# A change to a kernel

A Trainium2 kernel in raw Bass. Each change is traced through the code before it is run; then its result is given, and at the end why.

## The inputs

From the reference program:

~~~python
kernel_name = 'mk_cond_seq_d1_seqx_r4_7206e9'
~~~

The reference program's inputs, by name, type and shape:

~~~text
x: float32 [16, 256, 256]
cond_1024: float32 [16, 256]
L0_cond_W_ada: float32 [256, 256]
L0_cond_b_ada: float32 [256]
L0_cond_ln1_g: float32 [256]
L0_cond_ln1_b: float32 [256]
L0_cond_Wqkv: float32 [3072, 256]
L0_cond_qn_g: float32 [64]
L0_cond_qn_b: float32 [64]
L0_cond_kn_g: float32 [64]
L0_cond_kn_b: float32 [64]
L0_cond_Wout: float32 [256, 1024]
L0_cond_mlp_g: float32 [256]
L0_cond_mlp_b: float32 [256]
L0_cond_Wgate: float32 [8, 256]
L0_cond_fc1s: float32 [8, 1024, 256]
L0_cond_b1s: float32 [8, 1024]
L0_cond_fc2s: float32 [8, 256, 1024]
L0_cond_b2s: float32 [8, 256]
~~~

## The kernel

This version passes the check below. Parts that the changes do not touch are left out, as marked.

~~~python
import numpy as np
import concourse.bass as bass
from concourse import mybir
from contextlib import ExitStack
F32 = mybir.dt.float32
F32R = mybir.dt.float32r
BF16 = mybir.dt.bfloat16
I32 = mybir.dt.int32
U32 = mybir.dt.uint32
ALU = mybir.AluOpType
ACT = mybir.ActivationFunctionType
AX = mybir.AxisListType
P = 128
B, N, D = 16, 256, 256
H, HD = 16, 64
E, DD = 8, 1024
TOK = B * N
CAP = TOK // E
EPS = 1e-5
TT = N // P
DC = D // P
HC = DD // P
UNITS = H // 2
GU = UNITS // 2
GW = GU * 2 * HD
TILES = TOK // P
KT = CAP // P
ROW = D + E
BIG = 4096.0
BITS = 30
# ... lines 31 to 37 stand in the diff
def group_of(b, hp):
    return b * 2 + (3 if hp == 7 else 1 if hp in ODD_STEPS else 2)
def batch_slots(b):
    cur, nxt, prv = 0 <= b < B, b + 1 < B, 1 <= b <= B
# ... lines 42 to 47 left out
def make_counts():
# ... lines 49 to 53 left out
    for b in range(-1, B + 1):
        cur, nxt, prv = 0 <= b < B, b + 1 < B, 1 <= b <= B
        for hp, pos, name, who in batch_slots(b):
            key = (hp, pos)
            hit("slot", b, key)
            hit(who, b, key)
# ... lines 60 to 66 stand in the diff
            if live:
                hit(kind, b, 0)
# ... lines 69 to 75 left out
COUNTS = make_counts()
def through(kind, b, key):
    if isinstance(b, int):
        return COUNTS[kind, b, key]
    first, second = COUNTS[kind, FIRST_LOOPED, key], COUNTS[kind, FIRST_LOOPED + 1, key]
    step = second - first
    assert COUNTS[kind, LAST_LOOPED, key] == first + step * (LAST_LOOPED - FIRST_LOOPED)
    return b * step + (first - step * FIRST_LOOPED)
def bank_free(b, key):
# ... lines 85 to 87 left out
    who, count = COUNTS["free", bi, key]
    if isinstance(b, int):
        return who, count
    who1, c1 = COUNTS["free", bi + 1, key]
    who0, c0 = COUNTS["free", bi - 1, key]
    assert who0 == who1 == who and c1 - count == count - c0
# ... lines 94 to 99 stand in the diff
    def __call__(self, sem, count):
        if isinstance(count, int) and count <= 0:
            return
        self.eng.wait_ge(sem, count)
def over_batches(eng, batch):
    batch(-1, cur=False, nxt=True, prv=False)
    batch(0, cur=True, nxt=True, prv=False)
# ... lines 107 to 112 stand in the diff
    ctx = ExitStack()
    with ctx:
        place = [ctx]
        def sb(name, shape, dt=F32):
            return place[0].enter_context(nc.sbuf_tensor(name, shape, dt))
        def ps(name, shape):
            return ctx.enter_context(nc.psum_tensor(name, shape, F32))
        def sem(name):
            return ctx.enter_context(nc.semaphore(name))
        rows_dram = nc.dram_tensor("rows_dram", [TOK, ROW], F32, kind="Internal").ap()
        NV = vecs.shape[1]
        NCON = consts.shape[1]
        vec = sb("vec", [P, NV])
        con = sb("con", [P, NCON])
        LN1_G, LN1_B, B_ADA, MLP_G, MLP_B, GQ, BQ, GK, BK = 0, 2, 4, 6, 8, 10, 11, 12, 13
        ident = con[:, 0:P]
# ... lines 129 to 138 left out
        logit = sb("logit", [P, TILES, E])
        NH = 4 * GU * 2
        tok = sb("tok", [P, TT, D])
        xh2 = sb("xh2", [P, TT, D])
# ... lines 143 to 148 stand in the diff
        held_v = sb("held_v", [P, 1])
        mv = sb("mv", [P, 4, 2])
# ... lines 151 to 163 left out
        x_sb = sb("x_sb", [P, TT, D])
        xr_sb = sb("xr_sb", [P, TT, D])
        xh = sb("xh", [P, TT, D])
# ... lines 167 to 172 left out
        qn = [sb(f"qn{i}", [P, 4, GW]) for i in range(2)]
        ssum = sb("ssum", [P, NH])
# ... lines 175 to 177 left out
        qk_hi = [sb(f"qk_hi{i}", [P, 2 * N], F32R) for i in range(2)]
        qk_lo = [sb(f"qk_lo{i}", [P, 2 * N], F32R) for i in range(2)]
        m = [sb(f"m{i}", [P, 4], BF16) for i in range(2)]
        prob = [sb(f"prob{i}", [P, 2 * TT * N]) for i in range(2)]
# ... lines 182 to 188 stand in the diff
        o_lo = sb("o_lo", [P, UNITS, N], F32R)
        tokT = sb("tokT", [P, DC, N])
# ... lines 191 to 227 left out
        got = [sb(f"got{i}", [P, KT, ROW]) for i in range(2)]
        gT = sb("gT", [P, DC, CAP])
        gT_hi = sb("gT_hi", [P, DC, CAP], F32R)
        gT_lo = sb("gT_lo", [P, DC, CAP], F32R)
# ... lines 232 to 248 left out
        ch = [ps(f"ch{i}", [P, 512]) for i in range(2)]
        mx = ps("mx", [P, 1024])
        sc = ps("sc", [P, 1024])
        av = ps("av", [P, 512])
# ... lines 253 to 257 left out
        x_in = sem("x_in")
# ... lines 259 to 271 left out
        ones_ready = sem("ones_ready")
        qk_transposed = sem("qk_transposed")
        qk_evacuated = sem("qk_evacuated")
        hi_ready = sem("hi_ready")
        pre_scored = sem("pre_scored")
        max_ready = sem("max_ready")
# ... lines 278 to 287 stand in the diff
        wo_ready = sem("wo_ready")
        slot_filled = sem("slot_filled")
# ... lines 290 to 292 left out
        var_ready = sem("var_ready")
        log_var_done = sem("log_var_done")
        guess_ready = sem("guess_ready")
        rstd_ready = sem("rstd_ready")
# ... lines 297 to 307 stand in the diff
                self.eng, self.sem, self.base, self.n = eng, semaphore, base, 0
            def count(self):
# ... lines 310 to 314 left out
            def __call__(self, ins):
                self.n += 1
                ins.then_inc(self.sem, 1)
                self.eng.wait_ge(self.sem, self.count())
# ... lines 319 to 332 left out
        lists_spread = sem("lists_spread")
        index_ready = sem("index_ready")
# ... lines 335 to 340 stand in the diff
        b1_in = sem("b1_in")
        gT_lo_ready = sem("gT_lo_ready")
# ... lines 343 to 382 left out
        def next_pair(pair, par):
            return pair + 1 if par else pair
        def raw_w(par):
            return fcw[par][:, 0:W1], fcw[par][:, W1:W1 + W2]
        def flat(t):
            return t[:, :, :].rearrange("p a n -> p (a n)")
# ... lines 389 to 393 left out
        def phase23_sync(sp):
# ... lines 395 to 398 left out
            def load(e, par):
                src = experts[e] if isinstance(e, int) else experts[bass.ds(e, 1)].rearrange("o p n -> p (o n)")
                sp.dma_start(fcw[par][:, :], src[:, 0:W1 + W2]).then_inc(fc_in[par], 16)
            load(0, 0)
            load(1, 1)
            sp.dma_start(b1_sb[:, :, :], experts[:, :, W1 + W2:W1 + W2 + HC].rearrange("e p n -> p e n")).then_inc(b1_in, 16)
            sp.wait_ge(gates_ready, 1)
            sp.dma_start(rows_dram[:, D:ROW].rearrange("(t p) e -> p t e", p=P), gates[:, :, :]).then_inc(gates_out, 16)
            store_rows(sp, B)
            def expert(e, par):
                w_lo_wait(sp, 2, e)
                load(e + 2, par)
            expert(0, 0)
            expert(1, 1)
# ... lines 413 to 424 stand in the diff
            pool.wait_ge(tok_out, B * 16)
            def gather(e):
                par = e % 2
                if e >= 2:
                    pool.wait_ge(y_ready, (e - 1) * KT)
                for k in range(KT):
# ... lines 431 to 437 stand in the diff
                if e >= 1:
                    pool.wait_ge(scattered, 16 * KT * e)
                for k in range(KT):
                    pool.wait_ge(y_ready, e * KT + k + 1)
                    nc.gpsimd.indirect_dma_start(
                        out=out.rearrange("b n d -> (b n) d"),
                        out_offset=bass.IndirectOffsetOnAxis(ap=index[:, e * KT + k:e * KT + k + 1].bitcast(U32), axis=0),
                        in_=yout[e % 2][:, k, :], in_offset=None,
                        compute_op=ALU.add).then_inc(scattered, 16)
                if e + 2 < E:
                    gather(e + 2)
            pool.wait_ge(scattered, 16 * KT * E)
        def phase23_scalar(act, power_guess):
            act.wait_ge(logits_ready, 1)
            nc.scalar.activation(gates[:, :, :], gates[:, :, :], ACT.Exp).then_inc(exp_done, 1)
            def split_w1(pair, par):
                act.wait_ge(fc_in[par], (pair + 1) * 16)
                nc.scalar.activation(flat(w1_hi), raw_w(par)[0], ACT.Copy).then_inc(w1_hi_ready, 1)
# ... lines 456 to 464 stand in the diff
                                                   bias=vec[:, MLP_B + c:MLP_B + c + 1], scale=vec[:, MLP_G + c:MLP_G + c + 1])
                ins.then_inc(gT_ready, 1)
# ... lines 467 to 473 stand in the diff
                    act.wait_ge(fc1_done, e * HC + hc + 1)
                    if not (isinstance(e, int) and e == 0 and hc < 2):
                        act.wait_ge(y_split, e * HC + hc - 1)
                    b1 = (b1_sb[:, e, hc:hc + 1] if isinstance(e, int) else flat(b1_sb)[:, bass.ds(e * HC + hc, 1)])
                    nc.scalar.activation(yT[:, hc % 2, :], ch[hc % 2][:, :], ACT.Gelu_apprx_tanh, bias=b1).then_inc(gelu_done, 1)
# ... lines 479 to 483 left out
        def phase23_tensor(pe):
# ... lines 485 to 489 left out
            def totals(step):
                pe.wait_ge(counted_ready, step)
                nc.tensor.matmul(av[:, 0:3], same_b[:, :], cnt[:, :], start=True, stop=True).then_inc(totals_ready, 1)
# ... lines 493 to 499 left out
            nc.tensor.matmul(av[:, 4:8], same_expert, d4[:, :], start=False, stop=True).then_inc(firsts_ready, 1)
            pe.wait_ge(rank_ready, 1)
            for blk in range(2):
# ... lines 503 to 511 stand in the diff
            ins.then_inc(lists_ready, 1)
            pe.wait_ge(index_a_ready, 1)
            for h in range(2):
# ... lines 515 to 529 stand in the diff
                        pe.wait_ge(gelu_done, e * HC + hc - 1)
                    for c in range(DC):
                        cols = slice(hc * P, (hc + 1) * P)
                        ins = three_passes(ch[hc % 2][:, :], w1_hi[:, c, cols], w1_lo[:, c, cols], gT_hi[:, c, :], gT_lo[:, c, :],
# ... lines 534 to 540 stand in the diff
                    ins.then_inc(g_transposed, 1)
                pe.wait_ge(w2_hi_ready, e + 1)
                w_lo_wait(pe, 2, e)
                for k in range(KT):
                    if not (isinstance(e, int) and e == 0):
                        pe.wait_ge(fc2_read, (e - 1) * KT + k + 1)
# ... lines 547 to 554 left out
        def phase23_vector(dve, chain, last_rows):
# ... lines 556 to 642 left out
            dve.wait_ge(lists_spread, 1)
            V_.tensor_copy(index[:, :], pq[:, 0:E * KT]).then_inc(index_ready, 1)
# ... lines 645 to 652 stand in the diff
                    V_.tensor_copy(yT_hi[:, hc, :], yT[:, hc % 2, :]).then_inc(y_hi_ready, 1)
                    dve.wait_ge(y_hi_ready, e * HC + hc + 1)
                    low_part(yT_lo[:, hc, :], yT[:, hc % 2, :], yT_hi[:, hc, :], y_split)
                if not is_last(e):
# ... lines 657 to 663 stand in the diff
                for k in range(KT):
                    dve.wait_ge(fc2_done, e * KT + k + 1)
                    if k == 0 and not (isinstance(e, int) and e < 2):
                        dve.wait_ge(scattered, (e - 1) * (16 * KT))
                    b2 = b2_sb[:, e, :] if isinstance(e, int) else flat(b2_sb)[:, bass.ds(e * D, D)]
                    w = (got[par][:, k, D + e:D + e + 1] if isinstance(e, int) else got[par][:, k, bass.ds(e + D, 1)])
                    V_.tensor_tensor(ysum[:, k % 2, :], fc2_bank[k], b2, ALU.add).then_inc(fc2_read, 1)
# ... lines 671 to 688 stand in the diff
                           if not isinstance(b, int) else out[b - 1].rearrange("(t p) d -> p t d", p=P))
                    sp.dma_start(dst, tok[:, :, :]).then_inc(tok_out, 16)
                if cur:
                    src = (x[bass.ds(b, 1)].rearrange("o (t p) d -> p (o t) d", p=P)
                           if not isinstance(b, int) else x[b].rearrange("(t p) d -> p t d", p=P))
                    sp.dma_start(xr_sb[:, :, :], src).then_inc(xr_in, 16)
                if prv and not (isinstance(b, int) and b == B):
                    store_rows(sp, b)
            return batch
        @block.sync
        def _(sp):
            sp.dma_start(x_sb[:, :, :], x[0].rearrange("(t p) d -> p t d", p=P)).then_inc(x_in, 16)
# ... lines 701 to 704 left out
            for g in range(2):
                for c in range(DC):
                    src = w_qkvT[:, c, 0:2 * H * HD].rearrange("p (a g n) -> p g a n", a=2, g=2)[:, g, :, :]
                    sp.dma_start(raw_qk(g, c), src).then_inc(wqk_in[g][c], 16)
                if g == 0:
                    for c in range(DC):
                        sp.dma_start(raw_v(c), w_qkvT[:, c, 2 * H * HD:3 * H * HD]).then_inc(wv_in, 16)
            sp.dma_start(wo_sb[:, :, :], w_outT).then_inc(wsmall_in, 16)
            sp.dma_start(wg_sb[:, :, :], w_gateT).then_inc(wsmall_in, 16)
            over_batches(sp, sync_batch(sp))
            phase23_sync(sp)
# ... lines 716 to 721 stand in the diff
                ins = nc.gpsimd.tensor_tensor(w_lo[:, c, 2 * H * HD:], raw_v(c), w_hi[:, c, 2 * H * HD:].bitcast(F32), ALU.subtract)
                ins.then_inc(w_lo_rest_ready, 1)
            for c in range(DC):
                pool.wait_ge(wqk_hi_ready, DC + c + 1)
                nc.gpsimd.tensor_tensor(split_qk(w_lo, 1, c), raw_qk(1, c), split_qk(w_hi, 1, c).bitcast(F32),
                                        ALU.subtract).then_inc(w_lo_rest_ready, 1)
            def split_wout(pair):
                pool.wait_ge(wsmall_in, 32)
                nc.gpsimd.tensor_copy(wo_hi[:, pair, :], wo_sb[:, pair, :]).then_inc(wo_ready, 1)
# ... lines 731 to 745 stand in the diff
                    if (cur and hp > 0) or (hp == 0 and prv):
                        need(prob_ready, u)
                        need(attended, u - 2)
                        pr = prob[(hp - 1) % 2][:, :].rearrange("p (h t n) -> p h t n", h=2, t=TT)
                        nc.gpsimd.tensor_tensor(prob_sum[(hp - 1) % 2][:, :, :], pr[:, :, 0, :], pr[:, :, 1, :], ALU.add).then_inc(prob_summed, 1)
                    if (cur and nxt) or (cur and hp < UNITS - 1) or (nxt and hp == UNITS - 1):
                        need(hi_ready, u + 2)
                        need(scored, u)
                        nc.gpsimd.tensor_tensor(qk_lo[par][:, :], qkT[par][:, :], qk_hi[par][:, :].bitcast(F32), ALU.subtract).then_inc(lo_ready, 1)
                    if (cur and hp > 1) or (hp == 0 and prv):
# ... lines 756 to 777 stand in the diff
            power_guess(-1, 0)
            act.wait_ge(cond_in, 48)
            nc.scalar.activation(sig[:, :, :], condT_sb[:, :, :], ACT.Exp, scale=-1.0).then_inc(cond_exp_done, 1)
            def weights_high(g):
                for c in range(DC):
                    act.wait_ge(w_centred, DC * g + c + 1)
                    nc.scalar.activation(split_qk(w_hi, g, c), raw_qk(g, c), ACT.Copy).then_inc(wqk_hi_ready, 1)
                if g == 0:
                    act.wait_ge(wv_in, DC * 16)
                    for c in range(DC):
                        nc.scalar.activation(w_hi[:, c, 2 * H * HD:], raw_v(c), ACT.Copy).then_inc(wv_hi_ready, 1)
            def chunk(b, hp, pos):
                key = (hp, pos)
                bank = ch[slot_bank(b, key)]
                name, t = CHUNKS[key]
                g = group_of(b, hp)
# ... lines 794 to 800 stand in the diff
                else:
                    need(attended, (g - 1) * GU)
                    nc.scalar.activation(V[1 if hp in ODD_STEPS else 0][:, t, :], bank[:, :], ACT.Copy).then_inc(act_read, 1)
            def batch(b, cur, nxt, prv):
                for hp in range(UNITS):
# ... lines 806 to 808 left out
                    live = (hp, 0) in CHUNKS and (cur if hp < 2 else nxt)
                    if ahead:
                        need(qk_transposed, u + 2)
                        need(lo_ready, u)
                        nc.scalar.activation(qkT[par][:, 0:N], pq[:, 0:N], ACT.Identity,
                                             bias=vec[:, BQ:BQ + 1], scale=vec[:, GQ:GQ + 1])
                        nc.scalar.activation(qkT[par][:, N:2 * N], pq[:, N:2 * N], ACT.Identity,
                                             bias=vec[:, BK:BK + 1], scale=vec[:, GK:GK + 1]).then_inc(qk_evacuated, 1)
                        need(scored, u)
                        need(qk_evacuated, u + 2)
                        nc.scalar.activation(qk_hi[par][:, :], qkT[par][:, :], ACT.Copy).then_inc(hi_ready, 1)
# ... lines 820 to 823 left out
                    if hp == 6 and prv:
                        need(slot_filled, through("slot", b, (6, 0)))
                        nc.scalar.activation(tokT[:, :, :].rearrange("p c n -> p (c n)"),
                                             ch[slot_bank(b, (6, 0))][:, :], ACT.Copy).then_inc(act_read, 1)
                    if (hp == 1 and (cur or nxt) and not (isinstance(b, int) and b < 0)) or (hp == 5 and (nxt or prv) and not (isinstance(b, int) and b == B)):
# ... lines 829 to 835 stand in the diff
                        nc.scalar.activation(rec[:, :], log_sum[:, :], ACT.Exp, scale=-1.0).then_inc(inverse_ready, 1)
                    if cur:
                        need(scored, u + 1)
# ... lines 839 to 845 stand in the diff
                    if live:
                        chunk(b, hp, 1)
                    if hp == 1 and nxt:
# ... lines 849 to 852 left out
                        for c in range(DC):
                            bias = (bias1[:, c, b + 1:b + 2] if isinstance(b, int) else bias1[:, c, bass.ds(b + 1, 1)])
                            ins = nc.scalar.activation(hT[:, c, :], bank[:, c * N:(c + 1) * N], ACT.Identity,
                                                       bias=bias, scale=vec[:, LN1_G + c:LN1_G + c + 1])
# ... lines 857 to 867 stand in the diff
            chain = Chain(dve, dve_step)
            nc.vector.memset(mv[:, :, :], 1.0)
            chain(nc.vector.memset(var[:, :], 1.0))
            def silu_of_condition():
# ... lines 872 to 874 left out
                nc.vector.tensor_tensor(silu[:, :, :], sig[:, :, :], condT_sb[:, :, :], ALU.mult).then_inc(silu_ready, 1)
                dve.wait_ge(con_in, 16)
                nc.vector.tensor_scalar(neg_ident[:, :], ident, -1.0, None, ALU.mult).then_inc(consts_ready, 1)
# ... lines 878 to 897 left out
            def row_stats(rows, at):
                for t in range(TT):
                    ins = nc.vector.bn_stats(bn[:, at + t, :], rows[:, t, :])
                ins.then_inc(dve_step, 1)
                chain.n += 1
                dve.wait_ge(dve_step, chain.count())
                nc.vector.memset(held_v[:, :], 0.0)
                for t in range(TT):
                    ins = nc.vector.bn_aggr(mv[:, at + t, :], bn[:, at + t, :])
                chain(ins)
            def token_rows(b):
                need(rstd_ready, through("newton", b, 4))
                need(row_out, (b - 1) * 16)
                for t in range(TT):
# ... lines 912 to 922 stand in the diff
                                                  rstd[0][:, NH + 2 + t:NH + 3 + t], ALU.subtract, ALU.mult)
                ins.then_inc(xh2_ready, 1)
            def head_sums(b, hp, pos):
                name, t = CHUNKS[hp, pos]
                c = 2 * t + pos
# ... lines 928 to 933 stand in the diff
                    u = b * UNITS + hp
                    if hp == 1 and prv:
                        need(slot_filled, through("slot", b, (0, 2)))
# ... lines 937 to 939 left out
                        nc.vector.tensor_tensor(tok[:, :, :].rearrange("p t d -> p (t d)"), xr_sb[:, :, :].rearrange("p t d -> p (t d)"),
                                                ch[slot_bank(b, (0, 2))][:, :], ALU.subtract).then_inc(dve_read, 1)
# ... lines 942 to 946 left out
                    if hp == 2 and nxt:
                        need(act_read, through("act", b, (1, 2)))
                        chain(nc.vector.tensor_copy(hT_hi[:, :, :], hT[:, :, :]))
                        nc.vector.tensor_tensor(hT_lo[:, :, :], hT[:, :, :], hT_hi[:, :, :].bitcast(F32), ALU.subtract).then_inc(hT_split, 1)
                    if isinstance(b, int) and b < 0 and hp == 2:
                        first_low_parts()
                    if isinstance(b, int) and b < 0 and hp in (3, 4):
                        centre(1, hp - 3)
                    if (cur and hp > 0) or (hp == 0 and prv):
# ... lines 956 to 987 stand in the diff
                               else logit[:, :, :].rearrange("p t e -> p (t e)")[:, bass.ds((b - 1) * TT * E, TT * E)])
                        nc.vector.tensor_copy(dst, ch[slot_bank(b, (6, 1))][:, 0:TT * E]).then_inc(dve_read, 1)
                    if (cur and nxt) or (cur and hp < UNITS - 1) or (nxt and hp == UNITS - 1):
                        need(pre_scored, u + 2)
# ... lines 992 to 1016 stand in the diff
                    chain.base = (b - FIRST_LOOPED) * per
                batch(b, cur, nxt, prv)
                if not isinstance(b, int):
# ... lines 1020 to 1024 left out
        def _(pe):
# ... lines 1026 to 1056 left out
            def transposed(bank, rows):
# ... lines 1058 to 1060 left out
                ins.then_inc(slot_filled, 1)
            def batch(b, cur, nxt, prv):
                for hp in range(UNITS):
                    u = b * UNITS + hp
                    ahead = (cur and nxt) or (cur and hp < UNITS - 1) or (nxt and hp == UNITS - 1)
                    npar = (hp + 1) % 2
                    live = (hp, 0) in CHUNKS and (cur if hp < 2 else nxt)
# ... lines 1068 to 1074 stand in the diff
                        ins.then_inc(qk_transposed, 1)
                    if live:
# ... lines 1077 to 1081 left out
                    if (cur and hp > 0) or (hp == 0 and prv):
                        need(prob_ready, u)
                        need(divided, u - 1)
                        i = (hp - 1) % GU
                        gpar = ((hp - 1) // GU) % 2
# ... lines 1087 to 1093 stand in the diff
                                nc.tensor.matmul(av[hh * HD:(hh + 1) * HD, 0:N], V[gpar][:, jt, i * P + hh * HD:i * P + (hh + 1) * HD],
                                                 prob[(hp - 1) % 2][:, at:at + N], start=(jt == 0), stop=(jt == TT - 1))
# ... lines 1096 to 1100 left out
                    if cur:
# ... lines 1102 to 1111 left out
                        for jt in range(TT):
                            keys = slice(N + jt * P, N + (jt + 1) * P)
                            for k_part, q_part in ((qk_lo, qk_hi), (qk_hi, qk_lo), (qk_hi, qk_hi)):
                                for hh in range(2):
                                    rows = slice(hh * HD, (hh + 1) * HD)
                                    at = hh * TT * N + jt * N
# ... lines 1118 to 1120 left out
                    if ahead:
                        need(hi_ready, u + 2)
                        need(max_ready, u + 1)
                        for it in range(TT):
                            for hh in range(2):
                                rows = slice(hh * HD, (hh + 1) * HD)
                                at = (hh * TT + it) * N
# ... lines 1128 to 1195 left out
~~~

## The check

Each version is built for the chip and then run in the instruction-level simulator with its race detector on. The run must end, and the outputs must be finite and agree with the reference within bounds. A version can fail by a data race, a semaphore race, a deadlock, NaN or inf, wrong values, a read of memory that it has not written, or a refusal by the build. The simulator fills memory that was never written with NaN and refuses most reads of bytes that still belong to an earlier tile. The race detector takes semaphore waits and drains, with what follows from them, as order. Queue order serves between TensorE's matmuls and transposes, except in the row-tile case below; on another engine it does not order a compute instruction's write after an earlier compute instruction's read, whatever the distance. It also counts as data races, when nothing orders them, two engines on one PSUM bank and 32-partition quadrant, reads included; two matmuls from different row tiles of one tiling mode into one bank and quadrant; and two Pool instructions in which different Q7 cores both read or both write the same 16 partitions, the cores being counted from each operand's start partition. A wait on an engine's compute instruction covers its earlier compute instructions. Most reads of SBUF or PSUM bytes last written under another tensor's name are refused, padding included.

## Change 1, to the kernel above

~~~diff
--- before.py
+++ after.py
@@ -31,7 +31,7 @@
 STEPS = BITS // 2
 UPPER_STEPS = 7
 UNROLLED = 4
-FIRST_LOOPED, LAST_LOOPED = 2, B - 2
+FIRST_LOOPED, LAST_LOOPED = 2, B - 3
 CHUNKS = {(7, 0): ("q", 0), (7, 1): ("k", 0), (0, 0): ("q", 1), (0, 1): ("k", 1), (1, 0): ("v", 0), (1, 1): ("v", 1),
           (3, 0): ("q", 0), (3, 1): ("k", 0), (4, 0): ("q", 1), (4, 1): ("k", 1), (5, 0): ("v", 0), (5, 1): ("v", 1)}
 ODD_STEPS = (0, 1, 7)
@@ -60,7 +60,7 @@
             slots.append((b, key, who))
             if name in ("q", "k"):
                 hit("chunk", b, key)
-        for hp, live in ((0, cur or nxt), (4, nxt or prv)):
+        for hp, live in ((0, cur or b < 0), (4, nxt or prv)):
             if live:
                 hit("newton", b, hp)
         for kind, live in (("x_loaded", nxt), ("xr_loaded", cur), ("tok_stored", prv)):
@@ -94,6 +94,16 @@
     return who, b * (c1 - count) + (count - (c1 - count) * bi)
 def slot_bank(b, key):
     return COUNTS["bank", b if isinstance(b, int) else FIRST_LOOPED, key]
+def has_second(b):
+    return not isinstance(b, int) or b + 2 < B
+def xh_before(b, hp):
+    if hp == 0:
+        return 0
+    return b + 2
+def rows_before(b, hp):
+    if hp == 0:
+        return 0
+    return b - 1
 class Need:
     def __init__(self, eng):
         self.eng = eng
@@ -107,6 +117,7 @@
     batch(1, cur=True, nxt=True, prv=True)
     with eng.Fori(FIRST_LOOPED, LAST_LOOPED + 1) as b:
         batch(b, cur=True, nxt=True, prv=True)
+    batch(B - 2, cur=True, nxt=True, prv=True)
     batch(B - 1, cur=True, nxt=False, prv=True)
     batch(B, cur=False, nxt=False, prv=True)
 def build(nc, x, condT, w_adaT, vecs, w_qkvT, w_outT, w_gateT, experts, b2s, consts, out):
@@ -143,6 +154,7 @@
         var = sb("var", [P, NH + 4])
         log_var = sb("log_var", [P, NH + 4])
         guess = sb("guess", [P, NH + 4])
+        three_halves = sb("three_halves", [P, NH + 4])
         na = sb("na", [P, NH + 4])
         rstd = [sb(f"rstd{i}", [P, NH + 4]) for i in range(2)]
         bn = sb("bn", [P, 4, 6])
@@ -182,7 +194,6 @@
         prob_sum = [sb(f"prob_sum{i}", [P, 2, N]) for i in range(2)]
         log_sum = sb("log_sum", [P, N])
         rec = sb("rec", [P, N])
-        err = sb("err", [P, N])
         o_raw = sb("o_raw", [P, N])
         oT = [sb(f"oT{i}", [P, N]) for i in range(2)]
         o_hi = sb("o_hi", [P, UNITS, N], F32R)
@@ -278,10 +289,8 @@
         scored = sem("scored")
         prob_ready = sem("prob_ready")
         attended = sem("attended")
-        normed = sem("normed")
         o_hi_ready = sem("o_hi_ready")
         divided = sem("divided")
-        qn_pool_ready = sem("qn_pool_ready")
         lo_ready = sem("lo_ready")
         prob_summed = sem("prob_summed")
         o_split = sem("o_split")
@@ -297,11 +306,13 @@
         log_done = sem("log_done")
         inverse_ready = sem("inverse_ready")
         error_done = sem("error_done")
+        rough_done = sem("rough_done")
         hT_split = sem("hT_split")
         qn_ready = sem("qn_ready")
         xh_ready = sem("xh_ready")
         xh2_ready = sem("xh2_ready")
         dve_step = sem("dve_step")
+        pool_step = sem("pool_step")
         free_sem = {"act": act_read, "dve": dve_read}
         class Chain:
             def __init__(self, eng, semaphore, base=0):
@@ -335,6 +346,12 @@
         b2_in = sem("b2_in")
         fc_in = [sem(f"fc_in{i}") for i in range(2)]
         gathered = [sem(f"gathered{i}") for i in range(2)]
+        first_gathered = [sem(f"first_gathered{k}") for k in range(KT)]
+        first_transposed = sem("first_transposed")
+        first_full = sem("first_full")
+        first_other_full = sem("first_other_full")
+        first_hi_ready = sem("first_hi_ready")
+        first_other_hi = sem("first_other_hi")
         scattered = sem("scattered")
         g_transposed = sem("g_transposed")
         gT_ready = sem("gT_ready")
@@ -413,12 +430,13 @@
             with sp.Fori(1, E // 2 - 1) as i:
                 expert(i * 2, 0)
                 expert(i * 2 + 1, 1)
-        def phase23_pool(pool):
+        def phase23_pool(pool, refine):
             w1, w2 = raw_w(0)
             pool.wait_ge(w1_hi_ready, 1)
             nc.gpsimd.tensor_tensor(flat(w1_lo), w1, flat(w1_hi).bitcast(F32), ALU.subtract).then_inc(first_w1_lo_ready, 1)
             pool.wait_ge(w2_hi_ready, 1)
             nc.gpsimd.tensor_tensor(flat(w2_lo[0]), w2, flat(w2_hi[0]).bitcast(F32), ALU.subtract).then_inc(first_w2_lo_ready, 1)
+            refine(B - 1, 4, 1)
             pool.wait_ge(index_ready, 1)
             pool.wait_ge(gates_out, 16)
             pool.wait_ge(row_out, B * 16)
@@ -431,7 +449,7 @@
                     nc.gpsimd.indirect_dma_start(
                         out=got[par][:, k, :], out_offset=None, in_=rows_dram,
                         in_offset=bass.IndirectOffsetOnAxis(ap=index[:, e * KT + k:e * KT + k + 1].bitcast(U32), axis=0),
-                        compute_op=ALU.bypass).then_inc(gathered[par], 16)
+                        compute_op=ALU.bypass).then_inc(first_gathered[k] if isinstance(e, int) and e == 0 else gathered[par], 16)
             gather(0)
             gather(1)
             for e in range(E):
@@ -456,9 +474,8 @@
             def split_w2(par):
                 nc.scalar.activation(flat(w2_hi[par]), raw_w(par)[1], ACT.Copy).then_inc(w2_hi_ready, 1)
             def tokens(e):
-                act.wait_ge(g_transposed, e + 1)
-                if not (isinstance(e, int) and e == 0):
-                    act.wait_ge(gT_lo_ready, e)
+                act.wait_ge(g_transposed, e)
+                act.wait_ge(gT_lo_ready, e)
                 for dst in (gT_hi, gT):
                     for c in range(DC):
                         ins = nc.scalar.activation(dst[:, c, :], mx[:, c * CAP:(c + 1) * CAP], ACT.Identity,
@@ -467,7 +484,11 @@
             split_w1(0, 0)
             split_w2(0)
             power_guess(B - 1, 4, 1)
-            tokens(0)
+            act.wait_ge(first_transposed, 1)
+            nc.scalar.activation(gT[:, 0, :], ch[0][:, :], ACT.Identity,
+                                 bias=vec[:, MLP_B:MLP_B + 1], scale=vec[:, MLP_G:MLP_G + 1]).then_inc(first_full, 1)
+            act.wait_ge(first_full, 1)
+            nc.scalar.activation(gT_hi[:, 0, :], gT[:, 0, :], ACT.Copy).then_inc(first_hi_ready, 1)
             act.wait_ge(b1_in, 16)
             def expert(e, pair, par):
                 for hc in range(HC):
@@ -503,9 +524,9 @@
                 ins = nc.tensor.transpose(mx[:, 512 + blk * P:512 + (blk + 1) * P], rank[:, blk, :], ident)
             ins.then_inc(rank_transposed, 1)
             pe.wait_ge(hot_ready, 1)
-            for e in range(E):
-                q = 32 * (e % 4)
-                for t in range(TILES):
+            for t in range(TILES):
+                for e in range(E):
+                    q = 32 * (e % 4)
                     c = t * E + e
                     ins = nc.tensor.matmul(ch[e // 4][q:q + RA, 0:2 * RB], one_a[:, :, c], val_b[:, :, :, c].rearrange("p v b -> p (v b)"),
                                            start=(t == 0), stop=(t == TILES - 1))
@@ -515,15 +536,16 @@
                 ins = nc.tensor.matmul(pq[:, h * 4 * KT:(h + 1) * 4 * KT], spread_a[:, h, :, :].rearrange("p a b -> p (a b)"), same_tile,
                                        start=True, stop=True)
             ins.then_inc(lists_spread, 1)
-            pe.wait_ge(gathered[0], 16 * KT)
-            for c in range(DC):
-                for k in range(KT):
-                    ins = nc.tensor.transpose(mx[:, c * CAP + k * P:c * CAP + (k + 1) * P], got[0][:, k, c * P:(c + 1) * P], ident)
-            ins.then_inc(g_transposed, 1)
+            for k in range(KT):
+                pe.wait_ge(first_gathered[k], 16)
+                for c in range(DC):
+                    ins = nc.tensor.transpose(ch[c][:, k * P:(k + 1) * P], got[0][:, k, c * P:(c + 1) * P], ident)
+            ins.then_inc(first_transposed, 1)
             def expert(e, pair, par):
                 pe.wait_ge(w1_hi_ready, e + 1)
                 w_lo_wait(pe, 1, e)
-                pe.wait_ge(gT_ready, e + 1)
+                if not (isinstance(e, int) and e == 0):
+                    pe.wait_ge(gT_ready, e)
                 pe.wait_ge(gT_lo_ready, e + 1)
                 for hc in range(HC):
                     if not (isinstance(e, int) and e == 0 and hc < 2):
@@ -534,7 +556,7 @@
                                            c == 0, c == DC - 1)
                     ins.then_inc(fc1_done, 1)
                 if not is_last(e):
-                    pe.wait_ge(gathered[1 - par], (next_pair(pair, par) + 1) * (16 * KT))
+                    pe.wait_ge(gathered[1 - par], (next_pair(pair, par) + 1 - par) * (16 * KT))
                     for c in range(DC):
                         for k in range(KT):
                             ins = nc.tensor.transpose(mx[:, c * CAP + k * P:c * CAP + (k + 1) * P], got[1 - par][:, k, c * P:(c + 1) * P], ident)
@@ -645,8 +667,15 @@
             dve.wait_ge(b2_in, 16)
             def low_part(lo, full, hi, ready):
                 V_.tensor_tensor(lo, full, hi.bitcast(F32), ALU.subtract).then_inc(ready, 1)
-            dve.wait_ge(gT_ready, 1)
-            low_part(flat(gT_lo), flat(gT), flat(gT_hi), gT_lo_ready)
+            dve.wait_ge(first_transposed, 1)
+            V_.tensor_scalar(gT[:, 1, :], ch[1][:, :], vec[:, MLP_G + 1:MLP_G + 2], vec[:, MLP_B + 1:MLP_B + 2],
+                             ALU.mult, ALU.add).then_inc(first_other_full, 1)
+            dve.wait_ge(first_other_full, 1)
+            V_.tensor_copy(gT_hi[:, 1, :], gT[:, 1, :]).then_inc(first_other_hi, 1)
+            dve.wait_ge(first_other_hi, 1)
+            V_.tensor_tensor(gT_lo[:, 1, :], gT[:, 1, :], gT_hi[:, 1, :].bitcast(F32), ALU.subtract)
+            dve.wait_ge(first_hi_ready, 1)
+            V_.tensor_tensor(gT_lo[:, 0, :], gT[:, 0, :], gT_hi[:, 0, :].bitcast(F32), ALU.subtract).then_inc(gT_lo_ready, 1)
             def expert(e, pair, par):
                 for hc in range(HC):
                     dve.wait_ge(gelu_done, e * HC + hc + 1)
@@ -657,7 +686,7 @@
                     w1, w2 = raw_w(1 - par)
                     dve.wait_ge(w1_hi_ready, e + 2)
                     low_part(flat(w1_lo), w1, flat(w1_hi), w1_lo_ready)
-                    dve.wait_ge(gT_ready, e + 2)
+                    dve.wait_ge(gT_ready, e + 1)
                     low_part(flat(gT_lo), flat(gT), flat(gT_hi), gT_lo_ready)
                     dve.wait_ge(w2_hi_ready, e + 2)
                     low_part(flat(w2_lo[1 - par]), w2, flat(w2_hi[1 - par]), w2_lo_ready)
@@ -671,18 +700,17 @@
                     dve.wait_ge(fc2_read, e * KT + k + 1)
                     V_.tensor_scalar(yout[par][:, k, :], ysum[:, k % 2, :], w, None, ALU.mult).then_inc(y_ready, 1)
             over_experts(dve, expert)
-        POOL_CHUNKS = 1
-        def times_rstd(eng, par, c):
+        def times_rstd(par, c):
             r = rstd[par][:, c * 8:(c + 1) * 8].rearrange("p (h o) -> p h o", o=1).to_broadcast([P, 8, HD])
-            return eng.tensor_tensor(qn[par][:, c, :].rearrange("p (h d) -> p h d", d=HD),
+            return nc.vector.tensor_tensor(qn[par][:, c, :].rearrange("p (h d) -> p h d", d=HD),
                                      raw[:, c, :].rearrange("p (h d) -> p h d", d=HD), r, ALU.mult)
         def sync_batch(sp):
             need = Need(sp)
             def batch(b, cur, nxt, prv):
-                if nxt and not (isinstance(b, int) and b < 0):
-                    need(xh_ready, b + 1)
-                    sp.dma_start(x_sb[:, :, :], x[bass.ds(b + 1, 1)].rearrange("o (t p) d -> p (o t) d", p=P)
-                                 if not isinstance(b, int) else x[b + 1].rearrange("(t p) d -> p t d", p=P)).then_inc(x_in, 16)
+                if has_second(b):
+                    need(xh_ready, b + 2)
+                    sp.dma_start(x_sb[:, :, :], x[bass.ds(b + 2, 1)].rearrange("o (t p) d -> p (o t) d", p=P)
+                                 if not isinstance(b, int) else x[b + 2].rearrange("(t p) d -> p t d", p=P)).then_inc(x_in, 16)
                 if prv:
                     need(dve_read, through("dve", b, (0, 2)))
                     dst = (out[bass.ds(b - 1, 1)].rearrange("o (t p) d -> p (o t) d", p=P)
@@ -716,6 +744,24 @@
         @block.gpsimd
         def _(pool):
             need = Need(pool)
+            def refine(b, hp, extra=0):
+                count = through("newton", b, hp) + extra
+                n = NH + 4
+                dst, v, y, a = rstd[1 if hp == 0 else 0][:, 0:n], var[:, 0:n], guess[:, 0:n], na[:, 0:n]
+                need(guess_ready, count)
+                nc.gpsimd.tensor_tensor(a, y, y, ALU.mult).then_inc(pool_step, 1)
+                need(pool_step, count * 3 - 2)
+                nc.gpsimd.tensor_tensor(a, a, v, ALU.mult).then_inc(pool_step, 1)
+                need(pool_step, count * 3 - 1)
+                nc.gpsimd.tensor_tensor(a, three_halves[:, 0:n], a, ALU.subtract).then_inc(pool_step, 1)
+                need(pool_step, count * 3)
+                need(qn_ready, b * 2 + (0 if hp == 0 else 1))
+                need(xh_ready, xh_before(b, hp))
+                need(xh2_ready, rows_before(b, hp))
+                nc.gpsimd.tensor_tensor(dst, a, y, ALU.mult).then_inc(rstd_ready, 1)
+            nc.gpsimd.memset(three_halves[:, :], 1.5).then_inc(ones_ready, 1)
+            need(ones_ready, 1)
+            refine(-1, 0)
             nc.gpsimd.memset(ones[:, :], 1.0).then_inc(ones_ready, 1)
             for c in range(DC):
                 pool.wait_ge(wv_hi_ready, c + 1)
@@ -731,15 +777,6 @@
                 pool.wait_ge(wo_ready, 2 * pair + 1)
                 nc.gpsimd.tensor_tensor(wo_lo[:, pair, :], wo_sb[:, pair, :], wo_hi[:, pair, :].bitcast(F32), ALU.subtract).then_inc(wo_ready, 1)
             def batch(b, cur, nxt, prv):
-                def normalise(hp, c):
-                    par = 1 if hp == 0 else 0
-                    g = b * 2 + (1 if hp == 0 else 2)
-                    if c == 0:
-                        need(rstd_ready, through("newton", b, hp))
-                        need(qk_transposed, (g - 1) * GU)
-                    ins = times_rstd(nc.gpsimd, par, c)
-                    if c == POOL_CHUNKS - 1:
-                        ins.then_inc(qn_pool_ready, 1)
                 for hp in range(UNITS):
                     u = b * UNITS + hp
                     par = (hp + 1) % 2
@@ -756,22 +793,21 @@
                         for pair in ((hp - 2,) if hp else (UNITS - 2, UNITS - 1)):
                             need(o_hi_ready, u - 1 if pair != UNITS - 1 else u)
                             nc.gpsimd.tensor_tensor(o_lo[:, pair, :], oT[pair % 2][:, :], o_hi[:, pair, :].bitcast(F32), ALU.subtract).then_inc(o_split, 1)
-                    if hp == 1 and cur:
-                        normalise(0, 0)
-                    if hp == 5 and nxt:
-                        normalise(4, 0)
+                    if (hp == 1 and cur) or (hp == 5 and (nxt or prv) and not (isinstance(b, int) and b == B)):
+                        refine(b, hp - 1)
                     if isinstance(b, int) and b == 0:
                         split_wout(hp)
             over_batches(pool, batch)
-            phase23_pool(pool)
+            phase23_pool(pool, refine)
         @block.scalar
         def _(act):
             need = Need(act)
             def power_guess(b, hp, extra=0):
                 count = through("newton", b, hp) + extra
-                n = NH + (2 if hp == 0 else 4)
+                n = NH + 4
                 need(var_ready, count)
-                nc.scalar.activation(log_var[:, 0:n], var[:, 0:n], ACT.Ln).then_inc(log_var_done, 1)
+                need(rstd_ready, count - 1)
+                nc.scalar.activation(log_var[:, 0:n], var[:, 0:n], ACT.Ln, scale=2.0).then_inc(log_var_done, 1)
                 need(log_var_done, count)
                 nc.scalar.activation(guess[:, 0:n], log_var[:, 0:n], ACT.Exp, scale=-0.5).then_inc(guess_ready, 1)
             nc.scalar.preload_act_table_set("natural_log_exp_and_others")
@@ -794,7 +830,7 @@
                 need(slot_filled, through("slot", b, key))
                 if name != "v":
                     c = 2 * t + pos
-                    need(qn_ready if c >= POOL_CHUNKS else qn_pool_ready, g)
+                    need(qn_ready, g)
                     nc.scalar.activation(raw[:, c, :], bank[:, :], ACT.Copy)
                     need(chunk_summed, through("chunk", b, key) - 2)
                     nc.scalar.activation(sq[c % 2][:, :], bank[:, :], ACT.Square).then_inc(act_read, 1)
@@ -829,7 +865,6 @@
                         power_guess(b, hp - 1)
                     if (cur and hp > 0) or (hp == 0 and prv):
                         need(attended, u)
-                        need(error_done, u - 1)
                         need(divided, u - 1)
                         nc.scalar.activation(log_sum[:, :], av[:, N:2 * N], ACT.Ln).then_inc(log_done, 1)
                         need(log_done, u)
@@ -839,7 +874,7 @@
                         need(attended, u - 1)
                         nc.scalar.activation(prob[hp % 2][:, :], sc[:, :], ACT.Exp, scale=HD ** -0.5).then_inc(prob_ready, 1)
                     if (cur and hp > 0) or (hp == 0 and prv):
-                        need(normed, u)
+                        need(divided, u)
                         if hp == 1 and prv:
                             need(slot_filled, through("slot", b, (0, 2)))
                         nc.scalar.activation(o_hi[:, (hp - 1) % UNITS, :], oT[(hp - 1) % 2][:, :], ACT.Copy).then_inc(o_hi_ready, 1)
@@ -857,11 +892,6 @@
                         ins.then_inc(act_read, 1)
             over_batches(act, batch)
             phase23_scalar(act, power_guess)
-        def refine(chain, n, dst):
-            v, y, a = var[:, 0:n], guess[:, 0:n], na[:, 0:n]
-            chain(nc.vector.scalar_tensor_tensor(a, y, -0.5, y, ALU.mult, ALU.mult))
-            chain(nc.vector.tensor_tensor(a, a, v, ALU.mult))
-            nc.vector.scalar_tensor_tensor(dst[:, 0:n], a, 1.5, y, ALU.add, ALU.mult).then_inc(rstd_ready, 1)
         @block.vector
         def _(dve):
             need = Need(dve)
@@ -912,11 +942,14 @@
                     ins = nc.vector.tensor_scalar(xh2[:, t, :], tok[:, t, :], mv[:, 2 + t, 0:1],
                                                   rstd[0][:, NH + 2 + t:NH + 3 + t], ALU.subtract, ALU.mult)
                 ins.then_inc(xh2_ready, 1)
+            def input_rows(factors):
+                for t in range(TT):
+                    ins = nc.vector.tensor_scalar(xh[:, t, :], x_sb[:, t, :], mv[:, t, 0:1],
+                                                  factors[:, NH + t:NH + t + 1], ALU.subtract, ALU.mult)
+                ins.then_inc(xh_ready, 1)
             def last_rows():
                 row_stats(tok, 2)
-                nc.vector.tensor_scalar(var[:, NH + 2:NH + 4], mv[:, 2:4, 1], EPS, None, ALU.add).then_inc(var_ready, 1)
-                need(guess_ready, through("newton", B - 1, 4) + 1)
-                refine(chain, NH + 4, rstd[0])
+                nc.vector.tensor_scalar(var[:, NH + 2:NH + 4], mv[:, 2:4, 1], 0.5, 0.5 * EPS, ALU.mult, ALU.add).then_inc(var_ready, 1)
                 need(rstd_ready, through("newton", B - 1, 4) + 1)
                 for t in range(TT):
                     ins = nc.vector.tensor_scalar(xh2[:, t, :], tok[:, t, :], mv[:, 2 + t, 0:1],
@@ -928,6 +961,11 @@
                 need(act_read, through("act", b, (hp, pos)))
                 nc.vector.tensor_reduce(ssum[:, c * 8:(c + 1) * 8],
                                         sq[c % 2][:, :].rearrange("p (h d) -> p h d", d=HD), AX.X, ALU.add).then_inc(chunk_summed, 1)
+            need(x_in, 16)
+            row_stats(x_sb, 0)
+            nc.vector.tensor_scalar(var[:, NH:NH + 2], mv[:, 0:2, 1], 0.5, 0.5 * EPS, ALU.mult, ALU.add).then_inc(var_ready, 1)
+            need(rstd_ready, 1)
+            input_rows(rstd[1])
             def batch(b, cur, nxt, prv):
                 last_entry = isinstance(b, int) and b == B
                 for hp in range(UNITS):
@@ -956,32 +994,16 @@
                         need(o_split, u - 2)
                         need(inverse_ready, u)
                         o = oT[(hp - 1) % 2]
-                        nc.vector.tensor_tensor(err[:, :], av[:, N:2 * N], rec[:, :], ALU.mult).then_inc(error_done, 1)
-                        nc.vector.tensor_tensor(o_raw[:, :], av[:, 0:N], rec[:, :], ALU.mult).then_inc(divided, 1)
+                        nc.vector.tensor_tensor(av[:, N:2 * N], av[:, N:2 * N], rec[:, :], ALU.mult).then_inc(error_done, 1)
+                        nc.vector.tensor_tensor(o_raw[:, :], av[:, 0:N], rec[:, :], ALU.mult).then_inc(rough_done, 1)
                         need(error_done, u)
-                        need(divided, u)
-                        nc.vector.scalar_tensor_tensor(o[:, :], err[:, :], 2.0, o_raw[:, :], ALU.subtract, ALU.mult).then_inc(normed, 1)
-                    if (hp == 1 and (cur or nxt)) or (hp == 5 and (nxt or prv) and not last_entry):
-                        need(guess_ready, through("newton", b, hp - 1))
-                        if hp == 1 and cur:
-                            need(qn_pool_ready, b * 2)
-                        if hp == 5 and (cur or nxt):
-                            need(qn_pool_ready, b * 2 + 1)
-                        refine(chain, NH + (2 if hp == 1 else 4), rstd[1 if hp == 1 else 0])
-                    if hp == 1 and nxt:
-                        need(rstd_ready, through("newton", b, 0))
-                        if cur:
-                            need(slot_filled, through("slot", b - 1, (1, 2)))
-                        for t in range(TT):
-                            ins = nc.vector.tensor_scalar(xh[:, t, :], x_sb[:, t, :], mv[:, t, 0:1],
-                                                          rstd[1][:, NH + t:NH + t + 1], ALU.subtract, ALU.mult)
-                        ins.then_inc(xh_ready, 1)
-                    if hp == 0 and nxt:
-                        need(x_in, (b + 2) * 16)
+                        need(rough_done, u)
+                        nc.vector.scalar_tensor_tensor(o[:, :], av[:, N:2 * N], 2.0, o_raw[:, :], ALU.subtract, ALU.mult).then_inc(divided, 1)
+                    if hp == 3 and has_second(b):
+                        need(x_in, (b + 3) * 16)
                         row_stats(x_sb, 0)
                     if hp in (0, 3, 4, 7) and (cur if hp < 2 else nxt):
                         head_sums(b, hp, 0)
-                        head_sums(b, hp, 1)
                     if hp == 6 and prv:
                         need(slot_filled, through("slot", b, (6, 1)))
                         dst = (logit[:, (b - 1) * TT:b * TT, :].rearrange("p t e -> p (t e)") if isinstance(b, int)
@@ -992,25 +1014,36 @@
                         need(scored, u)
                         nc.vector.tensor_reduce(m[(hp + 1) % 2][:, :], mx[:, :].rearrange("p (a j) -> p a j", a=4),
                                                 AX.X, ALU.max).then_inc(max_ready, 1)
-                    if hp == 5 and prv and not last_entry:
+                    if hp in (0, 3, 4, 7) and (cur if hp < 2 else nxt):
+                        head_sums(b, hp, 1)
+                    if (hp == 2 and cur) or (hp == 6 and nxt):
+                        g = b * 2 + (1 if hp == 2 else 2)
+                        need(rstd_ready, through("newton", b, hp - 2))
+                        need(qk_transposed, (g - 1) * GU)
+                        for c in range(4):
+                            ins = times_rstd(1 if hp == 2 else 0, c)
+                        ins.then_inc(qn_ready, 1)
+                    if hp == 6 and prv and not last_entry:
                         token_rows(b)
-                    if (hp == 1 and cur) or (hp == 5 and nxt):
-                        g = b * 2 + (1 if hp == 1 else 2)
-                        need(rstd_ready, through("newton", b, hp - 1))
-                        need(qk_transposed, (g - 1) * GU)
-                        for c in range(POOL_CHUNKS, 4):
-                            ins = times_rstd(nc.vector, 1 if hp == 1 else 0, c)
-                        ins.then_inc(qn_ready, 1)
+                    if hp == 6 and has_second(b):
+                        need(rstd_ready, through("newton", b, 4))
+                        if cur:
+                            need(slot_filled, through("slot", b, (1, 2)))
+                        else:
+                            need(slot_filled, through("slot", -1, (1, 2)))
+                        input_rows(rstd[0])
                     if hp == 2 and prv and not last_entry:
                         need(dve_read, through("dve", b, (0, 2)))
                         row_stats(tok, 2)
-                    if (hp == 0 and (cur or nxt)) or (hp == 4 and (nxt or prv) and not last_entry):
+                    if (hp == 0 and cur) or (hp == 4 and (nxt or prv) and not last_entry):
+                        need(rstd_ready, through("newton", b, hp) - 1)
+                        if hp == 4:
+                            nc.vector.tensor_scalar(var[:, NH:NH + 4], mv[:, :, 1], 0.5, 0.5 * EPS, ALU.mult, ALU.add)
                         if cur if hp == 0 else nxt:
                             need(chunk_summed, through("chunk", b, (hp, 1)))
-                            chain(nc.vector.tensor_scalar(var[:, 0:NH], ssum[:, :], 1.0 / HD, EPS, ALU.mult, ALU.add))
-                        at = 0 if hp == 0 else 2
-                        nc.vector.tensor_scalar(var[:, NH + at:NH + at + 2], mv[:, at:at + 2, 1], EPS, None, ALU.add).then_inc(var_ready, 1)
-            per = 11
+                        ins = nc.vector.tensor_scalar(var[:, 0:NH], ssum[:, :], 0.5 / HD, 0.5 * EPS, ALU.mult, ALU.add)
+                        ins.then_inc(var_ready, 1)
+            per = 5
             def counted(b, cur, nxt, prv):
                 before = chain.n
                 if not isinstance(b, int):
@@ -1068,7 +1101,6 @@
                     if ahead:
                         gpar, i = ((hp + 1) // GU) % 2, (hp + 1) % GU
                         need(qn_ready, b * 2 + (hp + 1) // GU + 1)
-                        need(qn_pool_ready, b * 2 + (hp + 1) // GU + 1)
                         need(qk_evacuated, u + 1)
                         for c, at in ((0, 0), (2, 1), (1, 2), (3, 3)):
                             ins = nc.tensor.transpose(pq[:, at * P:(at + 1) * P], qn[gpar][:, c, i * P:(i + 1) * P], ident)
@@ -1087,7 +1119,7 @@
                         if i == 0:
                             need(act_read, through("act", b, (1, 1)) if hp == 5 else through("act", b, (0, 0)) - 1)
                             if isinstance(b, int) and b == 0:
-                                need(ones_ready, 1)
+                                need(ones_ready, 2)
                         for jt in range(TT):
                             for hh in range(2):
                                 at = hh * TT * N + jt * N
~~~

### Trace

Step 1. Hunks in order.
- LAST_LOOPED becomes B-3 = 13; batch 14 is peeled.
- "newton" counts: hp 0 is hit for `cur or b < 0`.
- New helpers `has_second`, `xh_before`, `rows_before`.
- Adds three_halves; removes err, normed, qn_pool_ready; adds rough_done, pool_step and the first_* semaphores.
- Phase 2/3: Pool `refine(B - 1, 4, 1)`; expert 0 gathers by first_gathered[k], is transposed into ch[0]/ch[1], and is evacuated by ScalarE and VectorE; the list matmuls swap t and e.
- qn is written wholly by VectorE. x loads run two batches ahead.
- Pool does the Newton step with pool_step; ones_ready reaches 2.
- ScalarE: Ln with scale 2.0, normed replaced by divided.
- VectorE: prologue rows, err held in av, reordered batch, `per = 5`.
- PE: drops qn_pool_ready, waits ones_ready 2.

Step 2. Newton counts. b=-1 gives 1 and 2, b=0 gives 3 and 4, b=15 gives 33 and 34, and the tail is 35. VectorE increments var_ready in the prologue (1), at hp 4 of b=-1 (2), and then at `(hp == 0 and cur)` and hp 4. At b=15, hp 4 has prv true, so 34; last_rows makes 35. The numbers agree. pool_step runs 3 per refinement: count 1 waits 1, 2, 3, and count 2 waits 4, 5, 6.

Step 3. Arithmetic. var now holds v/2, `ACT.Ln, scale=2.0` restores v, and Pool computes 1.5 - y*y*v/2, then times y. It is the same formula. All operands are SBUF. guess and na span NH+4 columns, and var was set to 1.0 in all of them. Does Pool overwrite na before its previous read ends? `need(rstd_ready, count - 1)` on ScalarE precedes guess_ready, on which Pool waits. VectorE overwrites var after `through("newton", b, hp) - 1` on rstd_ready, which follows both readers.

Step 4. Startup. ScalarE's power_guess(-1, 0) waits var_ready 1, which the VectorE prologue gives after x_in 16. Pool's refine(-1, 0) skips negative and zero counts and gives rstd_ready 1. input_rows writes xh, so xh_ready = 1. three_halves is written and waited for by `need(ones_ready, 1)`; PE waits 2 for ones.

Step 5. x pipeline. At b=-1 sync waits xh_ready 1 and loads x[1]; x_in is 32 and VectorE waits (b+3)*16 = 32. At hp 6 it writes xh for x[1], making xh_ready 2. At b=5: the load waits 7, the VectorE wait is 128, and xh_ready becomes 8. At b=13: x[15] is loaded after 15, and input_rows makes 16. At b=14, `b + 2 < B` is 16 < 16, false. So xh_ready has one prologue increment and fifteen from b=-1..13, 16 in all. The old input_rows site at hp 1 is removed, and last_rows increments nothing on xh_ready.

Step 6. Pool's guards before writing rstd. qn_ready: hp 2 of b makes it 2b+2, hp 6 makes it 2b+3. The hp-0 refinement waits 2b, the hp-4 one 2b+1, each the last reader of that buffer. For b=15 hp 4 this is 31, reached at b=14 hp 6. rows_before gives 14 at b=15; token_rows at b=1..14 give 14. The tail refinement waits only 14 although token_rows(15) is a fifteenth reader; is that a race? Its guess_ready follows last_rows' var_ready, which comes after row_stats' own dve_step wait, so those reads are covered.

Step 7. The third guard: `need(xh_ready, xh_before(b, hp))`, with `return b + 2` for hp 4. b=-1 wants 1, present. b=0 wants 2, from b=-1 hp 6. b=7 wants 9, from b=6. b=14 wants 16, from b=13. b=15 wants 17. Is the call made there? Pool's condition is `hp == 5 and (nxt or prv) and not (... b == B)`; batch(B - 1) has prv=True, so refine(15, 4) is issued. Need skips only counts at or below zero, so the engine gets wait_ge(xh_ready, 17). By step 5 the semaphore ends at 16. Nothing after it can help: VectorE at b=15 hp 6 runs token_rows, which waits rstd_ready 34, the very increment Pool withholds. Pool stays at the wait, VectorE stops at 34, and the rest starve.

Step 8. Could something fail earlier? Softmax: error_done and rough_done are waited for before the product; each instruction reads one tensor from PSUM, rec and o_raw being in SBUF. divided now ends the chain, and PE and Ln both wait divided u-1, so av is not touched by two engines. o_raw's rewrite follows inverse_ready, whose chain passes attended and divided.
qn: qn[1] is written at hp 2 after qk_transposed 8b, qn[0] at hp 6 after 8b+4, the last transposes of each. PE wants 2b+2 at hp 3 and 2b+3 at hp 7, both matched.
Chain: two row_stats of two steps plus hT_hi is 5, equal to `per`. The old 11 had two var chains and four refine chains more.
mv: bn_aggr rewrites it only after the chain wait that covers earlier readers. ssum is filled in all four chunks at b=-1 hp 3 and 4, before var reads it.

Step 9. Phase 2/3, briefly. In the swapped loops the eight experts occupy distinct bank and quadrant pairs, so each `start` clears only its own bits, as the Trainium skill's PSUM page defines a zero region. gathered[0] now counts from expert 2: pair+1 for par 1, consistent. gT_lo_ready 1 follows both readers of ch. This code lies beyond Pool's blocked wait anyway.

Step 10. Weighing. The certain fault is the wait for xh_ready 17 against 16 increments, at batch 15 on Pool, on every schedule. No earlier race or bad value shows in the printed lines; some VectorE and PE lines are left out and are not relied on. The forecast is a hang.

Verdict before the run: it deadlocks (chance of passing: 3 in 100).

### Result

The version deadlocked.

~~~text
DeadlockException: Deadlock detected!
simulate(): machine quiescent with 15 timeline(s) still parked — deadlock:
  The program has branches, so an instruction said to be still to come may never run.
  Core 0: PL is stuck at I-677 (EventSemaphore, just before kernel.py:761): xh_ready (Sem151) is 16 and must be >= 17. Everything found on this core that adds to it has run; DVE I-3009 (TensorScalarPtr, kernel.py:947) is the last in program order.
  Core 0: SP is stuck at I-126 (DMACopy, kernel.py:410): xh2_ready (Sem152) is 14 and must be >= 15. DVE I-3274 (TensorScalarPtr, kernel.py:942) would add 1, but comes 9 instructions after I-3261, where DVE is stuck; 1 more instruction would add to it.
  Core 0: DVE is stuck at I-3261 (TensorTensor, kernel.py:997): inverse_ready (Sem146) is 125 and must be >= 126. ACT I-2060 (Activation, kernel.py:871) would add 1, but comes 2 instructions after I-2057, where ACT is stuck; 2 more instructions would add to it.
  Core 0: ACT is stuck at I-2057 (EventSemaphore, just before kernel.py:869): attended (Sem130) is 125 and must be >= 126. PE I-6435 (Matmult, kernel.py:1130) would add 1, but comes 1 instruction after I-6434, where PE is stuck; 2 more inst
~~~

## Trying a fix

Step 7 found it: PL parks on `xh_ready`, 16 against 17, in `refine(15, 4)`, because `xh_before` returns b + 2 past the sixteenth batch. DVE's 125 against 126 on `inverse_ready` stops it at batch 15, hp 6, before `token_rows`, a little earlier than step 7 said.

~~~diff
--- before.py
+++ after.py
@@ -100,5 +100,5 @@
     if hp == 0:
         return 0
-    return b + 2
+    return min(b + 2, B) if isinstance(b, int) else b + 2
 def rows_before(b, hp):
     if hp == 0:
~~~

The guard now asks 16 at batches 14 and 15, which batch 13 supplies with the last read of x factors; looped batches ask at most 15. The tail call also asks 16. Its reuse of rstd[0] stays behind `token_rows(15)` through `var_ready` 35. The remaining risk is the untested last stage: the first gather, its split evacuation and the shifted counts, whose printed lines agree. Chance of passing: 87 in 100.

The patched version passed the check.

The run confirms that 16 increments satisfy batch 15 and the tail call, and that the last stage passes with its new counts; the patched version was not run on a chip. The patch cures the fault and adds no order, since looped batches ask what they asked before. It gives up no part of the change. The cap could also stand at the `need(xh_ready, xh_before(b, hp))` line.

## Why change 1 failed

The deciding rule is that a wait for a count that nobody supplies never ends. It comes from the code's counts, and the Trainium skill's page on hangs names unsatisfiable semaphore waits as a cause, so a chip would hang too (not run). Before the change `refine` ran on VectorE, the engine that also reads the factors for `xh`, and its two `chain` waits stood between those reads and the write of `rstd`, so no wait on `xh_ready` was needed there.

The trace in hindsight. The forecast was right, and step 7 decided it with the count from step 5. One detail of step 7 is false: "VectorE stops at 34". At b = 15, hp 6, the product into `av[:, N:2 * N]` precedes `token_rows`, and VectorE is parked on it, so the `rstd_ready` wait is not reached. The root wait is unaffected. In step 6, "each the last reader of that buffer" does not hold for `rstd[0]`: at hp 6 `token_rows` and `input_rows` read it after the products into `qn`, and the guards on `xh2_ready` and `xh_ready` are there for those reads. The doubt in step 6 about the tail's `xh2_ready` 14 was closed by `guess_ready` following VectorE's `var_ready`; the patched version keeps that count and passed. The deadlock left the phase 2/3 claims of step 9 untested in the failing version, and the patched version ran through that code without a fault.

To carry over. When a guard's count is a formula in the batch index, evaluate it at the last peeled batches and at any tail call, and compare it with the increments that the producer's own condition, here `b + 2 < B`, still allows.
